# A change to a kernel

A Trainium2 kernel in Tile for eight cores. Each change is traced through the code before it is run; then its result is given, and at the end why.

## The inputs

From the reference program:

~~~python
kernel_name = 'mk_conv_seq_d1_conv_nhwc96_fe286c'
_drawn_inputs = setup_float32
def setup_float32(seed: int = 0):
    np.random.seed(seed)
    _w = jnp.asarray
    def _rec_inputs():
        import jax
        import jax.numpy as jnp
        _gk = jax.random.key(0)
        x = -9.26e-05 + 0.9999 * jax.random.normal(jax.random.fold_in(_gk, 1), (8, 512, 96, 96), jnp.float32)
        return x
    x = _rec_inputs()
    def _L0_conv_setup():
        import jax, jax.numpy as jnp
        import numpy as np
        B, C, H, W = (8, 512, 96, 96)
        CQ = C // 8
        NEG = jnp.float32(1e+30)
        ks = jax.random.split(jax.random.key(0), 8)
        s = 0.05
        return {'x': jax.random.normal(ks[0], (B, C, H, W), jnp.float32), 'Wq': jax.random.normal(ks[1], (CQ, C), jnp.float32) * s, 'bq': jnp.zeros((CQ,), jnp.float32), 'Wk': jax.random.normal(ks[2], (CQ, C), jnp.float32) * s, 'bk': jnp.zeros((CQ,), jnp.float32), 'Wv': jax.random.normal(ks[3], (C, C), jnp.float32) * s, 'bv': jnp.zeros((C,), jnp.float32), 'gamma': jnp.full((1,), 0.1, jnp.float32)}
    _L0_conv_all = _L0_conv_setup()
    _L0_conv_in = {k: v for k, v in _L0_conv_all.items() if k in ('Wq', 'bq', 'Wk', 'bk', 'Wv', 'bv', 'gamma', )}
    del _L0_conv_all
    return {
        "x": x,
        "L0_conv_Wq": _L0_conv_in["Wq"],
        "L0_conv_bq": _L0_conv_in["bq"],
        "L0_conv_Wk": _L0_conv_in["Wk"],
        "L0_conv_bk": _L0_conv_in["bk"],
        "L0_conv_Wv": _L0_conv_in["Wv"],
        "L0_conv_bv": _L0_conv_in["bv"],
        "L0_conv_gamma": _L0_conv_in["gamma"],
    }
def setup_float32(seed=0):
    import zlib
    import numpy as np
    out = dict(_drawn_inputs(seed))
    spreads = {'L0_conv_bq': (0.0, 0.321), 'L0_conv_bk': (0.0, 0.8), 'L0_conv_bv': (0.0, 0.8)}
    factors = {}
    for name, (base, spread) in spreads.items():
        noise = np.random.default_rng([zlib.crc32(name.encode()), seed]).standard_normal(out[name].shape)
        drawn = base * np.exp(spread * noise) if base else spread * noise
        out[name] = jnp.asarray(drawn.astype(out[name].dtype))
    for name, factor in factors.items():
        out[name] = (out[name] * factor).astype(out[name].dtype)
    return out
def setup_inputs():
    return {k: jnp.asarray(v).astype(jnp.bfloat16) for k, v in setup_float32(0).items()}
~~~

## The kernel

This version passes the check below.

~~~python
import concourse.bass as bass
from concourse import mybir
from concourse.libnrt import (
    PhysicalAddress,
    get_dma_mask_from_physical,
    logical_to_physical_core_id,
)
from concourse.masks import make_identity
BF = mybir.dt.bfloat16
F32 = mybir.dt.float32
ACT = mybir.ActivationFunctionType
ALU = mybir.AluOpType
AX = mybir.AxisListType
C = 512
H = 96
HW = H * H
P = 128
KC = C // P
R8 = 8
NBLK = H // R8
RING = 3
LOOKAHEAD = 1
def input_shard_spec():
    return {"x": (("core_a", "core_b", "hbm"), None, None, None)}
class Funnel:
    def __init__(self, tc, cc, ring):
        self.tc, self.cc, self.ring = tc, cc, ring
        self.recv = cc.sems[: len(ring)]
        self.credit = cc.sems[len(ring) : 2 * len(ring)]
    def send(self, k, total_rounds, src):
        tc, cc = self.tc, self.cc
        nb = len(self.ring)
        s = k % nb
        buf = self.ring[s]
        for arm in tc.SwitchCoreId([mybir.EngineType.Pool], n=128):
            rank = arm.logical % 8
            base = arm.logical - rank
            phys = [logical_to_physical_core_id(base + r, arm.node_id_4) for r in range(8)]
            masks = {r: get_dma_mask_from_physical(phys[r], phys[0]) for r in range(1, 8)}
            if rank == 0:
                if k == 0:
                    cc.wait_entry_barrier(synchronizes=[b[:] for b in self.ring])
                ahead = k + LOOKAHEAD
                if nb <= ahead < total_rounds:
                    a = ahead % nb
                    cc.remote_sem_update_broadcast(self.credit[a], release=[self.ring[a][:]])
                    cc.wait_inc(self.credit[a], 2, block_collective=True)
                total = sum(bin(m).count("1") for m in masks.values())
                cc.wait_inc(self.recv[s], total, acquire=[buf[:]])
            else:
                pa = PhysicalAddress.from_phys(phys[0], node_id=arm.node_id_4)
                if k >= nb:
                    cc.wait_inc(self.credit[s], 2, block_collective=True)
                cc.remote_dma(
                    buf[:, rank - 1, :],
                    src,
                    remote_sem=self.recv[s],
                    pid=pa.pnc,
                    routing_id=pa.rid,
                    dma_engine_mask=masks[rank],
                )
        return buf
def kernel(tc, ins, outs):
    nc = tc.nc
    out = outs[0]
    x_in = ins["x"]
    is0 = nc.partition_id() == 0
    B8 = R8 * H
    with (
        tc.sbuf_pool(name="main", bufs=1) as mp,
        tc.sbuf_pool(name="vt", bufs=3) as vtp,
        tc.sbuf_pool(name="stage", bufs=2) as stp,
        tc.psum_pool(name="psA", bufs=3) as psA,
        tc.psum_pool(name="psB", bufs=2) as psB,
    ):
        x = [mp.tile([P, HW], BF, name=f"x{k}") for k in range(KC)]
        eH = mp.tile([H, HW], BF, name="eH")
        eW = mp.tile([H, HW], BF, name="eW")
        vcolA = mp.tile([P, HW], BF, name="vcolA")
        slots = [mp.tile([P, B8], BF, name=f"vrow{i}") for i in range(NBLK)]
        wvT = mp.tile([P, KC, C], BF, name="wvT")
        ident = mp.tile([P, P], BF, name="ident")
        gbv = mp.tile([P, KC], F32, name="gbv")
        fW = mp.tile([H, H], BF, name="fW")
        idh = ident[0:H, 0:H]
        def psa():
            return psA.tile([P, 2, 512], F32, name="a")
        def psb(dt=BF):
            return psB.tile([P, 512 if dt == F32 else 1024], dt, name="b")
        def two(ap):
            return ap.rearrange("p (b x) -> p b x", b=2)
        def four(ap):
            return ap.rearrange("p (b r w) -> p b r w", b=2, r=4)
        def blk(t, i):
            return t[:, i * B8 : (i + 1) * B8]
        def pblk(ps, n=P):
            return ps[0:n, :, 0 : 4 * H]
        def pblk4(ps, n=P):
            return pblk(ps, n).rearrange("p b (r w) -> p b r w", r=4)
        def psub(ps, j, n=P):
            return ps[0:n, j // 4, (j % 4) * H : (j % 4 + 1) * H]
        def colview(t, h0, n, np_=P):
            return t[0:np_, :].rearrange("p (w h) -> p h w", h=H)[:, h0 : h0 + n, :]
        def bc8(ap):
            return ap.unsqueeze(2).to_broadcast([H, R8, H])
        def v_matmul(c, i):
            ps = psa()
            for b in range(2):
                t0 = (i * 2 + b) * 4 * H
                for k in range(KC):
                    nc.tensor.matmul(ps[:, b, 0 : 4 * H], wvT[:, k, c * P : (c + 1) * P], x[k][:, t0 : t0 + 4 * H], start=k == 0, stop=k == KC - 1)
            return ps
        def v_unit(c, i, vcol, slot):
            ps = v_matmul(c, i)
            nc.scalar.copy(colview(vcol, i * R8, R8).rearrange("p (b r) w -> p b r w", b=2), pblk4(ps))
            if slot is not None:
                if c == 0:
                    nc.scalar.copy(two(slot[:]), pblk(ps))
                else:
                    nc.vector.tensor_copy(out=two(slot[:]), in_=pblk(ps))
        def transpose_rows(v):
            tp = psb()
            for j in range(R8):
                nc.tensor.transpose(tp[0:H, j * P : (j + 1) * P], v[:, j * H : (j + 1) * H], ident[:])
            vt = vtp.tile([H, R8, P], BF, name="vt")
            nc.scalar.copy(vt[:].rearrange("p r c -> p (r c)"), tp[0:H, :])
            return vt
        def direct_rows(c, i):
            ps = psa()
            for j in range(R8):
                t0 = (i * R8 + j) * H
                for k in range(KC):
                    nc.tensor.matmul(ps[0:H, j // 4, (j % 4) * P : (j % 4 + 1) * P], x[k][:, t0 : t0 + H], wvT[:, k, c * P : (c + 1) * P], start=k == 0, stop=k == KC - 1)
            vt = vtp.tile([H, R8, P], BF, name="vt")
            nc.scalar.copy(vt[:].rearrange("p (b r) c -> p b (r c)", b=2), ps[0:H])
            return vt
        def apply(vt, e, i):
            ps = psa()
            for j in range(R8):
                col = i * R8 + j
                nc.tensor.matmul(psub(ps, j), vt[:, j, :], e[:, col * H : (col + 1) * H], start=True, stop=True)
            return ps
        def h_out(c, i, vcol, vt):
            ps = apply(vt, eH, i)
            nc.vector.scalar_tensor_tensor(
                four(blk(vcol, i)),
                pblk4(ps),
                gbv[:, c : c + 1],
                x[c][:].rearrange("p (h w) -> p w h", h=H)[:, i * R8 : (i + 1) * R8, :].rearrange("p (b r) h -> p b r h", b=2),
                ALU.add,
                ALU.add,
            )
        def transpose_e(e, i):
            tp = psb()
            for j in range(R8):
                nc.tensor.transpose(tp[0:H, j * H : (j + 1) * H], e[:, (i * R8 + j) * H : (i * R8 + j + 1) * H], idh)
            nc.scalar.copy(blk(e, i), tp[0:H, 0:B8])
        def subtract(ps, nm):
            for b in range(2):
                nc.tensor.matmul(
                    ps[0:H, b, 0 : 4 * H], idh, nm[:, b * 4 : b * 4 + 4].unsqueeze(2).to_broadcast([H, 4, H]), start=False, stop=True, skip_group_check=True
                )
        with tc.sbuf_pool(name="ph1", bufs=1) as p1:
            QC = p1.tile([P, HW], BF, name="QC")
            KN = p1.tile([P, HW], BF, name="KN")
            QB = [p1.tile([P, B8], BF, name=f"QB{i}") for i in range(3)]
            wqkT = p1.tile([P, KC, P], BF, name="wqkT")
            identf = p1.tile([H, H], F32, name="identf")
            mask4 = p1.tile([H, 4 * H], BF, name="mask4")
            b16 = p1.tile([P, 1], BF, name="b16")
            bqk = p1.tile([P, 1], F32, name="bqk")
            g16 = p1.tile([P, 1], BF, name="g16")
            gam = p1.tile([P, 1], F32, name="gam")
            bv16 = p1.tile([P, KC], BF, name="bv16")
            nmW = p1.tile([H, H], BF, name="nmW")
            nmWT = p1.tile([H, H], BF, name="nmWT")
            sW = p1.tile([H, H], F32, name="sW")
            sWT = p1.tile([H, H], F32, name="sWT")
            nmH = p1.tile([H, H], BF, name="nmH")
            nm = p1.tile([H, H], BF, name="nm")
            dW = p1.tile([H, H], F32, name="dW")
            wW = p1.tile([H, H], F32, name="wW")
            sH = p1.tile([H, H], F32, name="sH")
            rS = p1.tile([H, H], F32, name="rS")
            fWT = p1.tile([H, H], BF, name="fWT")
            wqk_nat = vcolA[:, 0:C]
            wv_nat = vcolA[:, C : C + KC * C].rearrange("p (o c) -> p o c", o=KC)
            nc.scalar.dma_start(out=wqk_nat[0:64, :], in_=ins["L0_conv_Wq"][:, :])
            nc.scalar.dma_start(out=wqk_nat[64:128, :], in_=ins["L0_conv_Wk"][:, :])
            for rb in range(6):
                for k in range(KC):
                    nc.sync.dma_start(
                        out=x[k][:, rb * 1536 : (rb + 1) * 1536],
                        in_=x_in[0, k * P : (k + 1) * P, rb * 16 : (rb + 1) * 16].rearrange("c h w -> c (h w)"),
                    )
            with nc.allow_non_contiguous_dma(reason="small per-partition vectors"):
                nc.scalar.dma_start(out=b16[0:64, :], in_=ins["L0_conv_bq"][:].unsqueeze(1))
                nc.scalar.dma_start(out=b16[64:128, :], in_=ins["L0_conv_bk"][:].unsqueeze(1))
                nc.scalar.dma_start(out=wv_nat, in_=ins["L0_conv_Wv"][:, :].rearrange("(o p) c -> p o c", p=P))
                nc.scalar.dma_start(out=g16[:], in_=ins["L0_conv_gamma"][:].unsqueeze(0).to_broadcast([P, 1]))
                nc.scalar.dma_start(out=bv16[:], in_=ins["L0_conv_bv"][:].rearrange("(k p) -> p k", p=P))
            make_identity(nc, ident[:])
            for t in QB:
                nc.vector.memset(t[64:128, :].bitcast(F32), 0.0)
            nc.vector.memset(KN[64:128, 0 : 4 * B8].bitcast(F32), 0.0)
            nc.gpsimd.memset(KN[64:128, 4 * B8 : HW].bitcast(F32), 0.0)
            nc.gpsimd.memset(QC[64:128, :].bitcast(F32), 0.0)
            t = psb()
            for k in range(KC):
                nc.tensor.transpose(t[:, k * P : (k + 1) * P], wqk_nat[:, k * P : (k + 1) * P], ident[:])
            nc.vector.tensor_copy(out=wqkT[:], in_=t[:, 0 : KC * P].rearrange("p (k c) -> p k c", k=KC))
            nc.vector.tensor_copy(out=bqk[:], in_=b16[:])
            def wv_setup():
                nc.vector.tensor_copy(out=gam[:], in_=g16[:])
                nc.vector.tensor_scalar(gbv[:], bv16[:], gam[:, 0:1], None, ALU.mult)
                for k in range(KC):
                    t = psb()
                    for o in range(KC):
                        nc.tensor.transpose(t[:, o * P : (o + 1) * P], wv_nat[:, o, k * P : (k + 1) * P], ident[:])
                    nc.scalar.activation(wvT[:, k, :], t[:, 0:C], ACT.Copy, scale=gam[:, 0:1])
                nc.vector.tensor_copy(out=identf[:], in_=idh)
                for r in range(4):
                    nc.vector.tensor_scalar(mask4[:, r * H : (r + 1) * H], idh, -1e30, None, ALU.mult)
            def qk(i):
                ps = psa()
                for b in range(2):
                    t0 = (i * 2 + b) * 4 * H
                    for k in range(KC):
                        nc.tensor.matmul(ps[:, b, 0 : 4 * H], wqkT[:, k, :], x[k][:, t0 : t0 + 4 * H], start=k == 0, stop=k == KC - 1)
                return ps
            def qk_evac(i, ps):
                q = QB[i % 3]
                nc.scalar.activation(two(q[0:64, :]), ps[0:64, :, 0 : 4 * H], ACT.Identity, bias=bqk[0:64, 0:1])
                nc.vector.tensor_scalar(two(blk(KN, i)[0:64]), ps[64:128, :, 0 : 4 * H], bqk[64:128, 0:1], None, ALU.add)
            def q_col(i):
                q = QB[i % 3][0:64, :]
                if i < NBLK - 2:
                    nc.gpsimd.tensor_copy(
                        out=QC[0:64, :].rearrange("p (w h) -> p w h", h=H)[:, :, i * R8 : (i + 1) * R8], in_=q.rearrange("p (h w) -> p w h", h=R8)
                    )
                else:
                    nc.vector.tensor_copy(out=colview(QC, i * R8, R8, 64), in_=q.rearrange("p (h w) -> p h w", h=R8))
            def e_row(i):
                ps = psa()
                for j in range(R8):
                    nc.tensor.matmul(psub(ps, j, H), QB[i % 3][:, j * H : (j + 1) * H], KN[:, (i * R8 + j) * H : (i * R8 + j + 1) * H], start=j % 4 == 0, stop=j % 4 == 3)
                nc.vector.tensor_reduce(nmW[:, i * R8 : (i + 1) * R8].rearrange("p (b r) -> p b r", b=2), pblk4(ps, H), AX.X, ALU.max, negate=True)
                return ps
            def e_row_exp(i, ps):
                subtract(ps, nmW[:, i * R8 : (i + 1) * R8])
                nc.scalar.activation(two(blk(eW, i)), pblk(ps, H), ACT.Exp)
                nc.vector.tensor_reduce(sW[:, i * R8 : (i + 1) * R8], blk(eW, i).rearrange("p (r w) -> p r w", r=R8), AX.X, ALU.add)
            v_queue = list(range(NBLK))
            def v0():
                if v_queue:
                    i = v_queue.pop(0)
                    v_unit(0, i, vcolA, slots[i])
            qk_evac(0, qk(0))
            wv_setup()
            q_col(0)
            for i in range(1, NBLK + 1):
                ep = e_row(i - 1)
                if i < NBLK:
                    qp = qk(i)
                    qk_evac(i, qp)
                    q_col(i)
                e_row_exp(i - 1, ep)
                if len(v_queue) > 3:
                    v0()
            tp = psb()
            nc.tensor.transpose(tp[0:H, 0:H], nmW[:], idh)
            nc.vector.tensor_copy(out=nmWT[:], in_=tp[0:H, 0:H])
            def cols(i):
                return slice(i * R8, (i + 1) * R8)
            def h_energy(i):
                ps = psa()
                kc = KN[:].rearrange("p (g w) -> p w g", w=H)
                for b in range(2):
                    nc.tensor.matmul(ps[0:H, b, 0 : 4 * H], idh, mask4[:], start=True, stop=False)
                    for r in range(4):
                        w = i * R8 + b * 4 + r
                        nc.tensor.matmul(ps[0:H, b, r * H : (r + 1) * H], QC[:, w * H : (w + 1) * H], kc[:, w, :], start=False, stop=r == 3)
                s = cols(i)
                nc.vector.tensor_reduce(nmH[:, s].rearrange("p (b r) -> p b r", b=2), pblk4(ps, H), AX.X, ALU.max, negate=True)
                nc.vector.tensor_tensor(nm[:, s], nmH[:, s], nmWT[:, s], ALU.min)
                nc.vector.tensor_tensor(dW[:, s], nm[:, s], nmWT[:, s], ALU.subtract)
                return ps
            def h_exp(i, ps):
                s = cols(i)
                subtract(ps, nm[:, s])
                nc.scalar.activation(two(blk(eH, i)), pblk(ps, H), ACT.Exp)
                nc.scalar.activation(wW[:, s], dW[:, s], ACT.Exp)
                e3 = blk(eH, i).rearrange("p (r w) -> p r w", r=R8)
                nc.vector.tensor_reduce(sH[:, s], e3, AX.X, ALU.add)
            def h_norm(i):
                s = cols(i)
                e3 = blk(eH, i).rearrange("p (r w) -> p r w", r=R8)
                nc.gpsimd.tensor_tensor(rS[:, s], sWT[:, s], wW[:, s], ALU.mult)
                nc.gpsimd.tensor_tensor(rS[:, s], rS[:, s], sH[:, s], ALU.add)
                nc.vector.reciprocal(rS[:, s], rS[:, s])
                nc.gpsimd.tensor_tensor(fWT[:, s], wW[:, s], rS[:, s], ALU.mult)
                nc.gpsimd.tensor_tensor(e3, e3, bc8(rS[:, s]), ALU.mult)
            vts = {}
            eps = {}
            for i in range(NBLK + 4):
                if i < NBLK:
                    eps[i] = h_energy(i)
                v0()
                if 0 <= i - 3 < NBLK:
                    transpose_e(eH, i - 3)
                    vts[i - 3] = transpose_rows(blk(vcolA, i - 3))
                if 0 <= i - 4 < NBLK:
                    h_out(0, i - 4, vcolA, vts.pop(i - 4))
                if i < NBLK:
                    h_exp(i, eps.pop(i))
                if i == 0:
                    tp = psb(F32)
                    nc.tensor.transpose(tp[0:H, 0:H], sW[:], identf[:])
                    nc.vector.tensor_copy(out=sWT[:], in_=tp[0:H, 0:H])
                if 0 <= i - 1 < NBLK:
                    h_norm(i - 1)
            tp = psb()
            nc.tensor.transpose(tp[0:H, 0:H], fWT[:], idh)
            nc.vector.tensor_copy(out=fW[:], in_=tp[0:H, 0:H])
        def w_scale(i):
            e3 = blk(eW, i).rearrange("p (r w) -> p r w", r=R8)
            nc.vector.tensor_tensor(e3, e3, bc8(fW[:, i * R8 : (i + 1) * R8]), ALU.mult)
        with tc.sbuf_pool(name="ph2", bufs=1, reuse_waits="tile") as p2:
            vcolB = p2.tile([P, HW], BF, name="vcolB")
            ring = [p2.tile([P, 7, B8], BF, name=f"ring{i}") for i in range(RING)]
            vcols = [vcolA, vcolB]
            with tc.collective(replica_groups=[list(range(8))], shared_outs=[b[:] for b in ring], sems=2 * RING) as cc:
                fn = Funnel(tc, cc, ring)
                held = {i: slots[i] for i in range(NBLK)}
                free = []
                rounds = 0
                for c in range(KC):
                    vcol, ncol = vcols[c % 2], vcols[(c + 1) % 2]
                    order = [i for i in range(NBLK) if i in held] + [i for i in range(NBLK) if i not in held]
                    nheld = {}
                    work = []
                    hvt = {}
                    def v_step(i):
                        slot = free.pop(0) if free else None
                        if slot is not None:
                            nheld[i] = slot
                        v_unit(c + 1, i, ncol, slot)
                    def h_pre(i):
                        hvt[i] = transpose_rows(blk(ncol, i))
                    def h_fin(i):
                        h_out(c + 1, i, ncol, hvt.pop(i))
                    if c + 1 < KC:
                        work += [(1.6, v_step, i) for i in range(NBLK)]
                        work += [(0.52, h_pre, 0)]
                        for i in range(NBLK):
                            if i + 1 < NBLK:
                                work += [(0.52, h_pre, i + 1)]
                            work += [(0.4, h_fin, i)]
                    per = sum(w[0] for w in work) / NBLK
                    done = 0.0
                    def advance(to):
                        nonlocal done
                        while work and done + work[0][0] / 2 <= to:
                            cost, f, i = work.pop(0)
                            f(i)
                            done += cost
                    def pre(i):
                        if i in held:
                            return transpose_rows(held[i])
                        return direct_rows(c, i)
                    if c == 0:
                        w_scale(order[0])
                        w_scale(order[1])
                        transpose_e(eW, order[0])
                    nxt = pre(order[0])
                    for n, i in enumerate(order):
                        vt = nxt
                        advance(per * (n + 0.5))
                        if n + 1 < NBLK:
                            if c == 0:
                                transpose_e(eW, order[n + 1])
                            nxt = pre(order[n + 1])
                        if c == 0 and n + 2 < NBLK:
                            w_scale(order[n + 2])
                        ps = apply(vt, eW, i)
                        dst = held[i] if i in held else stp.tile([P, B8], BF, name="stage")
                        nc.vector.tensor_tensor(four(dst[:]), pblk4(ps), colview(vcol, i * R8, R8).rearrange("p (b r) w -> p b r w", b=2), ALU.add)
                        buf = fn.send(rounds, KC * NBLK, dst[:])
                        rounds += 1
                        hs = slice(i * R8, (i + 1) * R8)
                        cs = slice(c * P, (c + 1) * P)
                        nc.sync.dma_start(cond=is0, cond_hint=True, out=out[0, cs, hs].rearrange("c h w -> c (h w)"), in_=dst[:])
                        nc.sync.dma_start(cond=is0, cond_hint=True, out=out[1:8, cs, hs].rearrange("b c h w -> c b (h w)"), in_=buf[:])
                        if i in held:
                            free.append(held[i])
                        advance(per * (n + 1))
                    advance(1e9)
                    held = nheld
~~~

## The check

Each version is built for the chip and then run in the instruction-level simulator with its race detector on. The run must end, and the outputs must be finite and agree with the reference within bounds. A version can fail by a data race, a semaphore race, a deadlock, NaN or inf, wrong values, a read of memory that it has not written, or a refusal by the build. The simulator fills memory that was never written with NaN and refuses most reads of bytes that still belong to an earlier tile. Tile gives a tile its slot at its first write; tiles of one tag take their slots in the order in which the code first writes them, while other ready work may be reordered; a deadlock over slots is found when the kernel is built. The race detector takes semaphore waits and drains, with what follows from them, as order. Queue order serves between TensorE's matmuls and transposes, except in the row-tile case below; on another engine it does not order a compute instruction's write after an earlier compute instruction's read, whatever the distance. It also counts as data races, when nothing orders them, two engines on one PSUM bank and 32-partition quadrant, reads included; two matmuls from different row tiles of one tiling mode into one bank and quadrant; and two Pool instructions in which different Q7 cores both read or both write the same 16 partitions, the cores being counted from each operand's start partition. A wait on an engine's compute instruction covers its earlier compute instructions. Most reads of SBUF or PSUM bytes last written under another tensor's name are refused, padding included.

## Change 1, to the kernel above

~~~diff
--- before.py
+++ after.py
@@ -18,8 +18,9 @@
 KC = C // P
 R8 = 8
 NBLK = H // R8
-RING = 3
-LOOKAHEAD = 1
+RING = 6
+PIECE = 4
+LOOKAHEAD = 3
 def input_shard_spec():
     return {"x": (("core_a", "core_b", "hbm"), None, None, None)}
 class Funnel:
@@ -43,8 +44,12 @@
                 ahead = k + LOOKAHEAD
                 if nb <= ahead < total_rounds:
                     a = ahead % nb
+                    if ahead >= 2 * nb:
+                        cc.wait_inc(self.credit[a], 2, block_collective=True)
                     cc.remote_sem_update_broadcast(self.credit[a], release=[self.ring[a][:]])
-                    cc.wait_inc(self.credit[a], 2, block_collective=True)
+                if k == total_rounds - 1:
+                    for a in range(nb):
+                        cc.wait_inc(self.credit[a], 2, block_collective=True)
                 total = sum(bin(m).count("1") for m in masks.values())
                 cc.wait_inc(self.recv[s], total, acquire=[buf[:]])
             else:
@@ -114,10 +119,7 @@
             ps = v_matmul(c, i)
             nc.scalar.copy(colview(vcol, i * R8, R8).rearrange("p (b r) w -> p b r w", b=2), pblk4(ps))
             if slot is not None:
-                if c == 0:
-                    nc.scalar.copy(two(slot[:]), pblk(ps))
-                else:
-                    nc.vector.tensor_copy(out=two(slot[:]), in_=pblk(ps))
+                nc.vector.tensor_copy(out=two(slot[:]), in_=pblk(ps))
         def transpose_rows(v):
             tp = psb()
             for j in range(R8):
@@ -155,6 +157,9 @@
             for j in range(R8):
                 nc.tensor.transpose(tp[0:H, j * H : (j + 1) * H], e[:, (i * R8 + j) * H : (i * R8 + j + 1) * H], idh)
             nc.scalar.copy(blk(e, i), tp[0:H, 0:B8])
+        def w_scale(i):
+            e3 = blk(eW, i).rearrange("p (r w) -> p r w", r=R8)
+            nc.vector.tensor_tensor(e3, e3, bc8(fW[:, i * R8 : (i + 1) * R8]), ALU.mult)
         def subtract(ps, nm):
             for b in range(2):
                 nc.tensor.matmul(
@@ -163,7 +168,7 @@
         with tc.sbuf_pool(name="ph1", bufs=1) as p1:
             QC = p1.tile([P, HW], BF, name="QC")
             KN = p1.tile([P, HW], BF, name="KN")
-            QB = [p1.tile([P, B8], BF, name=f"QB{i}") for i in range(3)]
+            QB = [p1.tile([P, B8], BF, name=f"QB{i}") for i in range(4)]
             wqkT = p1.tile([P, KC, P], BF, name="wqkT")
             identf = p1.tile([H, H], F32, name="identf")
             mask4 = p1.tile([H, 4 * H], BF, name="mask4")
@@ -183,15 +188,15 @@
             sH = p1.tile([H, H], F32, name="sH")
             rS = p1.tile([H, H], F32, name="rS")
             fWT = p1.tile([H, H], BF, name="fWT")
+            tree = [p1.tile([H, R8, 48], F32, name=f"tree{i}") for i in range(2)]
             wqk_nat = vcolA[:, 0:C]
             wv_nat = vcolA[:, C : C + KC * C].rearrange("p (o c) -> p o c", o=KC)
             nc.scalar.dma_start(out=wqk_nat[0:64, :], in_=ins["L0_conv_Wq"][:, :])
             nc.scalar.dma_start(out=wqk_nat[64:128, :], in_=ins["L0_conv_Wk"][:, :])
-            for rb in range(6):
+            for h0, h1 in ((0, 8), (8, 16), (16, 32), (32, 48), (48, 64), (64, 80), (80, 96)):
                 for k in range(KC):
                     nc.sync.dma_start(
-                        out=x[k][:, rb * 1536 : (rb + 1) * 1536],
-                        in_=x_in[0, k * P : (k + 1) * P, rb * 16 : (rb + 1) * 16].rearrange("c h w -> c (h w)"),
+                        out=x[k][:, h0 * H : h1 * H], in_=x_in[0, k * P : (k + 1) * P, h0:h1].rearrange("c h w -> c (h w)")
                     )
             with nc.allow_non_contiguous_dma(reason="small per-partition vectors"):
                 nc.scalar.dma_start(out=b16[0:64, :], in_=ins["L0_conv_bq"][:].unsqueeze(1))
@@ -229,11 +234,11 @@
                         nc.tensor.matmul(ps[:, b, 0 : 4 * H], wqkT[:, k, :], x[k][:, t0 : t0 + 4 * H], start=k == 0, stop=k == KC - 1)
                 return ps
             def qk_evac(i, ps):
-                q = QB[i % 3]
+                q = QB[i % 4]
                 nc.scalar.activation(two(q[0:64, :]), ps[0:64, :, 0 : 4 * H], ACT.Identity, bias=bqk[0:64, 0:1])
                 nc.vector.tensor_scalar(two(blk(KN, i)[0:64]), ps[64:128, :, 0 : 4 * H], bqk[64:128, 0:1], None, ALU.add)
             def q_col(i):
-                q = QB[i % 3][0:64, :]
+                q = QB[i % 4][0:64, :]
                 if i < NBLK - 2:
                     nc.gpsimd.tensor_copy(
                         out=QC[0:64, :].rearrange("p (w h) -> p w h", h=H)[:, :, i * R8 : (i + 1) * R8], in_=q.rearrange("p (h w) -> p w h", h=R8)
@@ -243,13 +248,19 @@
             def e_row(i):
                 ps = psa()
                 for j in range(R8):
-                    nc.tensor.matmul(psub(ps, j, H), QB[i % 3][:, j * H : (j + 1) * H], KN[:, (i * R8 + j) * H : (i * R8 + j + 1) * H], start=j % 4 == 0, stop=j % 4 == 3)
+                    nc.tensor.matmul(psub(ps, j, H), QB[i % 4][:, j * H : (j + 1) * H], KN[:, (i * R8 + j) * H : (i * R8 + j + 1) * H], start=j % 4 == 0, stop=j % 4 == 3)
                 nc.vector.tensor_reduce(nmW[:, i * R8 : (i + 1) * R8].rearrange("p (b r) -> p b r", b=2), pblk4(ps, H), AX.X, ALU.max, negate=True)
                 return ps
             def e_row_exp(i, ps):
                 subtract(ps, nmW[:, i * R8 : (i + 1) * R8])
                 nc.scalar.activation(two(blk(eW, i)), pblk(ps, H), ACT.Exp)
-                nc.vector.tensor_reduce(sW[:, i * R8 : (i + 1) * R8], blk(eW, i).rearrange("p (r w) -> p r w", r=R8), AX.X, ALU.add)
+                e3 = blk(eW, i).rearrange("p (r w) -> p r w", r=R8)
+                t = tree[i % 2]
+                nc.gpsimd.tensor_tensor(t[:], e3[:, :, 0:48], e3[:, :, 48:96], ALU.add)
+                nc.gpsimd.tensor_tensor(t[:, :, 0:24], t[:, :, 0:24], t[:, :, 24:48], ALU.add)
+                nc.gpsimd.tensor_tensor(t[:, :, 0:12], t[:, :, 0:12], t[:, :, 12:24], ALU.add)
+            def e_row_sum(i):
+                nc.vector.tensor_reduce(sW[:, i * R8 : (i + 1) * R8], tree[i % 2][:, :, 0:12], AX.X, ALU.add)
             v_queue = list(range(NBLK))
             def v0():
                 if v_queue:
@@ -257,16 +268,20 @@
                     v_unit(0, i, vcolA, slots[i])
             qk_evac(0, qk(0))
             wv_setup()
+            qk_evac(1, qk(1))
             q_col(0)
-            for i in range(1, NBLK + 1):
-                ep = e_row(i - 1)
+            for i in range(2, NBLK + 2):
+                ep = e_row(i - 2)
                 if i < NBLK:
-                    qp = qk(i)
-                    qk_evac(i, qp)
-                    q_col(i)
-                e_row_exp(i - 1, ep)
-                if len(v_queue) > 3:
+                    qk_evac(i, qk(i))
+                e_row_exp(i - 2, ep)
+                if i - 1 < NBLK:
+                    q_col(i - 1)
+                if NBLK - len(v_queue) < (i - 1) * 0.75:
                     v0()
+                if i >= 3:
+                    e_row_sum(i - 3)
+            e_row_sum(NBLK - 1)
             tp = psb()
             nc.tensor.transpose(tp[0:H, 0:H], nmW[:], idh)
             nc.vector.tensor_copy(out=nmWT[:], in_=tp[0:H, 0:H])
@@ -291,10 +306,11 @@
                 nc.scalar.activation(two(blk(eH, i)), pblk(ps, H), ACT.Exp)
                 nc.scalar.activation(wW[:, s], dW[:, s], ACT.Exp)
                 e3 = blk(eH, i).rearrange("p (r w) -> p r w", r=R8)
-                nc.vector.tensor_reduce(sH[:, s], e3, AX.X, ALU.add)
+                nc.gpsimd.tensor_tensor(tree[i % 2][:], e3[:, :, 0:48], e3[:, :, 48:96], ALU.add)
             def h_norm(i):
                 s = cols(i)
                 e3 = blk(eH, i).rearrange("p (r w) -> p r w", r=R8)
+                nc.vector.tensor_reduce(sH[:, s], tree[i % 2][:], AX.X, ALU.add)
                 nc.gpsimd.tensor_tensor(rS[:, s], sWT[:, s], wW[:, s], ALU.mult)
                 nc.gpsimd.tensor_tensor(rS[:, s], rS[:, s], sH[:, s], ALU.add)
                 nc.vector.reciprocal(rS[:, s], rS[:, s])
@@ -311,6 +327,13 @@
                     vts[i - 3] = transpose_rows(blk(vcolA, i - 3))
                 if 0 <= i - 4 < NBLK:
                     h_out(0, i - 4, vcolA, vts.pop(i - 4))
+                if i == NBLK + 1:
+                    tp = psb()
+                    nc.tensor.transpose(tp[0:H, 0:H], fWT[:], idh)
+                    nc.vector.tensor_copy(out=fW[:], in_=tp[0:H, 0:H])
+                    w_scale(0)
+                if i == NBLK + 2:
+                    transpose_e(eW, 0)
                 if i < NBLK:
                     h_exp(i, eps.pop(i))
                 if i == 0:
@@ -319,15 +342,9 @@
                     nc.vector.tensor_copy(out=sWT[:], in_=tp[0:H, 0:H])
                 if 0 <= i - 1 < NBLK:
                     h_norm(i - 1)
-            tp = psb()
-            nc.tensor.transpose(tp[0:H, 0:H], fWT[:], idh)
-            nc.vector.tensor_copy(out=fW[:], in_=tp[0:H, 0:H])
-        def w_scale(i):
-            e3 = blk(eW, i).rearrange("p (r w) -> p r w", r=R8)
-            nc.vector.tensor_tensor(e3, e3, bc8(fW[:, i * R8 : (i + 1) * R8]), ALU.mult)
         with tc.sbuf_pool(name="ph2", bufs=1, reuse_waits="tile") as p2:
             vcolB = p2.tile([P, HW], BF, name="vcolB")
-            ring = [p2.tile([P, 7, B8], BF, name=f"ring{i}") for i in range(RING)]
+            ring = [p2.tile([P, 7, PIECE * H], BF, name=f"ring{i}") for i in range(RING)]
             vcols = [vcolA, vcolB]
             with tc.collective(replica_groups=[list(range(8))], shared_outs=[b[:] for b in ring], sems=2 * RING) as cc:
                 fn = Funnel(tc, cc, ring)
@@ -369,9 +386,7 @@
                             return transpose_rows(held[i])
                         return direct_rows(c, i)
                     if c == 0:
-                        w_scale(order[0])
                         w_scale(order[1])
-                        transpose_e(eW, order[0])
                     nxt = pre(order[0])
                     for n, i in enumerate(order):
                         vt = nxt
@@ -385,12 +400,15 @@
                         ps = apply(vt, eW, i)
                         dst = held[i] if i in held else stp.tile([P, B8], BF, name="stage")
                         nc.vector.tensor_tensor(four(dst[:]), pblk4(ps), colview(vcol, i * R8, R8).rearrange("p (b r) w -> p b r w", b=2), ALU.add)
-                        buf = fn.send(rounds, KC * NBLK, dst[:])
-                        rounds += 1
-                        hs = slice(i * R8, (i + 1) * R8)
                         cs = slice(c * P, (c + 1) * P)
-                        nc.sync.dma_start(cond=is0, cond_hint=True, out=out[0, cs, hs].rearrange("c h w -> c (h w)"), in_=dst[:])
-                        nc.sync.dma_start(cond=is0, cond_hint=True, out=out[1:8, cs, hs].rearrange("b c h w -> c b (h w)"), in_=buf[:])
+                        nc.sync.dma_start(
+                            cond=is0, cond_hint=True, out=out[0, cs, i * R8 : (i + 1) * R8].rearrange("c h w -> c (h w)"), in_=dst[:]
+                        )
+                        for p0 in range(0, R8, PIECE):
+                            buf = fn.send(rounds, KC * H // PIECE, dst[:, p0 * H : (p0 + PIECE) * H])
+                            rounds += 1
+                            hs = slice(i * R8 + p0, i * R8 + p0 + PIECE)
+                            nc.sync.dma_start(cond=is0, cond_hint=True, out=out[1:8, cs, hs].rearrange("b c h w -> c b (h w)"), in_=buf[:])
                         if i in held:
                             free.append(held[i])
                         advance(per * (n + 1))
~~~

### Trace

1. The diff in order, without judgement.
 - Constants: `RING = 6`, `PIECE = 4`, `LOOKAHEAD = 3`.
 - `Funnel.send`: rank 0 waits `credit[a]` before its broadcast, and only for `ahead >= 2 * nb`. Six closing waits come at the last round.
 - `v_unit`: the slot copy is always on VectorE.
 - `w_scale` is defined earlier. `QB` has 4 tiles. New `tree[2]`, `[H, 8, 48]` F32.
 - The x loads go in seven row ranges.
 - `e_row_exp`: three Pool adds into `tree`; `e_row_sum` reduces them. The loop is deeper, with `q_col` later.
 - `h_exp`: one Pool add; `h_norm` reduces it.
 - The `fWT` transpose, `w_scale(0)` and `transpose_e(eW, 0)` move into the h loop.
 - Ring tiles are half size. There are two sends per block, and the `out[0]` DMA comes first.

2. Credits. `total_rounds = KC * H // PIECE` = 96; 48 blocks × 2 pieces = 96, so the last k is 95. Broadcasts: `6 <= k + 3 < 96`, so k = 3..92, ahead 6..95, or 15 per slot. Waits before a broadcast: ahead 12..95, 14 per slot. Closing waits at k = 95: one per slot. That is 15 against 15 on rank 0. A sender waits for k = 6..95, also 15 per slot. The counts balance.

3. Can two increments of one credit be outstanding? On rank 0, slot 0 is broadcast at k = 3 (ahead 6). At k = 9 (ahead 12) `cc.wait_inc(self.credit[a], 2, ...)` consumes it before the second broadcast, so at most one is outstanding there. On a sender, the ahead-12 broadcast carries `release=[self.ring[0][:]]`. That needs the output DMA of round 6 to be finished, which needs `recv[0]` of round 6. The sender posts this only after its own wait for the round-6 credit. The chain orders each increment after the earlier wait.

4. Does the wait order hang? At k = 3 rank 0 releases slot 0, whose round 0 has been received and whose output DMA is queued on SP. At k = 9 it waits a credit that it broadcast itself at k = 3. At k = 95 the waits concern broadcasts of k = 87..92, already issued. Senders run six rounds without credit, then need round 6's, issued at rank 0's k = 3, which needs rounds 0 to 2 only. No cycle. `recv[s]` for round k+6 cannot arrive before its credit, so each wait meets one round's increments.

5. Shapes of a piece. `dst[:, p0*H:(p0+4)*H]` is [128, 384], as is `buf[:, rank - 1, :]`. The output view `out[1:8, cs, hs]` gives [128, 7, 384], equal to `buf[:]`. All seven peers fill planes 0..6 before `acquire=[buf[:]]`, so no byte of an older phase-1 tensor is read. The entry barrier still synchronizes every ring tile, now six.

6. SBUF, in bytes per partition, padded to 32.
 - main: x 73728, eH and eW 36864, vcolA 18432, slots 18432, wvT 4096, ident 256, gbv 32, fW 192 = 152032.
 - vt 3 × 2048 = 6144; stage 2 × 1536 = 3072; running total 161248.
 - ph1: QC and KN 36864, QB 6144, wqkT 1024, identf 384, mask4 768, five small tiles 160, nmW and nmWT 384, sW and sWT 768, nmH and nm 384, dW, wW, sH and rS 1536, fWT 192, tree 3072 = 51680.
 - Total 212928. ph2 is 18432 + 32256 = 50688, which is smaller.
 The Trainium skill's page on SBUF gives 224 KiB less 16 KiB of scratch, 212992. The sum fits with 64 bytes left. The page says "≈208", so this is the tightest point, but nothing printed takes more.

7. `QB` rotation. `for t in QB` zeroes partitions 64..127 of all four. Before the loop blocks 0 and 1 are evacuated. i = 2: `e_row(0)`, `qk_evac(2)`, `q_col(1)`. i = 11: `e_row(9)`, `qk_evac(11)`, `q_col(10)`. i = 12: `e_row(10)`, `q_col(11)`. i = 13: `e_row(11)`. Every row block and every QC column block is covered. `QB[0]` is rewritten at i = 4 after `e_row(0)` and `q_col(0)` in program order; Tile adds the waits for these tracked accesses.

8. The tree. `e_row_exp(0)` at i = 2 fills `tree[0]`: 96 → 48 → 24 → 12. `e_row_sum(0)` at i = 3 reads 0:12 before `e_row_exp(2)` refills at i = 4. At i = 13 `e_row_sum(10)` runs, and `e_row_sum(NBLK - 1)` follows the loop, so sW is complete before its transpose. In the h phase, `h_exp(i)` writes `tree[i % 2]` with 48 sums; `h_norm(i)` one iteration later reduces all 48, before `h_exp(i+2)`. Sums stay in F32, so the values agree up to rounding.

9. Are the Pool adds legal? All operands are SBUF, start at partition 0 and cover 96 partitions, so each Q7 core reads and writes only its own 16. The in-place `t[:, :, 0:24]` output coincides exactly with its first input. The RAW and WAR with VectorE's reduce get semaphores from Tile. No PSUM operand reaches Pool.

10. PSUM. psA takes 3 × 2 banks and psB 2 × 1, eight in all. In one trip `ep` holds a slot, `qk(i)` takes a second and frees it through `qk_evac`, and `v0` takes a third; tiles are first written in code order, so nothing waits on a later one. In `v_unit` ScalarE and VectorE now read one `ps` for c = 0 as well. The skill's PSUM page makes overlapping reads a collision, but Tile serializes a same-bank pair of two engines within a tensor, so they are ordered.

11. The v queue. The test `NBLK - len(v_queue) < (i - 1) * 0.75` ends at 9 units by i = 13, since 12 × 0.75 = 9. Blocks 9, 10, 11 come from `v0()` at h trips 0, 1, 2, ahead of `transpose_rows(blk(vcolA, 9))` at trip 12. `wv_setup` reads `wv_nat` in vcolA before the first `v0`.

12. The moved `fW`. `h_norm(11)` runs at i = 12 and completes fWT; the transpose is at i = 13, `w_scale(0)` the same trip, `transpose_e(eW, 0)` at 14. The range ends at 15. For c = 0 `held` is all twelve, so `order[0]` is 0; `w_scale(order[1])` and later blocks follow, each scaled once and transposed once.

13. The x ranges 0-8, 8-16, 16-32, … 80-96 tile all rows, each with matching width `(h1 - h0) * H`. The `out[0]` DMA and both sends only read `dst`; the next writer of that slot or stage tile waits on all three.

14. Weighing: no fault stood. The riskiest new access is the deferred credit wait, closed by `if ahead >= 2 * nb: cc.wait_inc(...)` and the six closing waits. The remaining doubt is the 64 bytes of SBUF headroom. The forecast is a pass.

Verdict before the run: it passes the check (chance of passing: 82 in 100).

### Result

The version was refused by the build.

~~~text
ValueError: Not enough space for pool "ph1" with 50.46875 kb per partition, max_allocated=0 in MemoryType.SB. There was 50.375 kb per partition left
Pool allocated at kernel.py:200
~~~

## Trying a fix

The message gives pool "ph1" 50.46875 kb, or 51680 bytes per partition, against 50.375 kb, or 51584, left: 96 bytes too few. The need matches step 6's sum; the room it assumed, 212992 - 161248 = 51744, is 160 bytes more than the build offers. Three lines raised ph1 from 47072 bytes: the fourth `QB` tile adds 1536 and the two `tree` tiles add 3072. A repair must free at least 96 bytes while both are alive. `nmH` takes 192 and serves only as the first input of the `ALU.min` that writes `nm` on the same columns. Reducing directly into `nm` and taking the minimum in place leaves 51488. This keeps the deeper pipeline, the F32 sums and the six ring tiles. The later `ph2` needs 50688, so it needs no mending.

~~~diff
--- before.py
+++ after.py
@@ -182,5 +182,4 @@
             sW = p1.tile([H, H], F32, name="sW")
             sWT = p1.tile([H, H], F32, name="sWT")
-            nmH = p1.tile([H, H], BF, name="nmH")
             nm = p1.tile([H, H], BF, name="nm")
             dW = p1.tile([H, H], F32, name="dW")
@@ -297,6 +296,6 @@
                         nc.tensor.matmul(ps[0:H, b, r * H : (r + 1) * H], QC[:, w * H : (w + 1) * H], kc[:, w, :], start=False, stop=r == 3)
                 s = cols(i)
-                nc.vector.tensor_reduce(nmH[:, s].rearrange("p (b r) -> p b r", b=2), pblk4(ps, H), AX.X, ALU.max, negate=True)
-                nc.vector.tensor_tensor(nm[:, s], nmH[:, s], nmWT[:, s], ALU.min)
+                nc.vector.tensor_reduce(nm[:, s].rearrange("p (b r) -> p b r", b=2), pblk4(ps, H), AX.X, ALU.max, negate=True)
+                nc.vector.tensor_tensor(nm[:, s], nm[:, s], nmWT[:, s], ALU.min)
                 nc.vector.tensor_tensor(dW[:, s], nm[:, s], nmWT[:, s], ALU.subtract)
                 return ps
~~~

Without `nmH`, ph1 takes 51488 bytes against 51584, so it fits with 96 to spare. The in-place minimum covers exactly its first input, keeps the BF dtype, and has the form that `w_scale` already uses on VectorE; Tile orders the reduce, the minimum and the later readers. The values stay the same. What remains is a fault that the build hid, most likely in the deferred credit waits, whose counts and order still balance on recount. Chance of passing: 82 in 100.

The patched version passed the check.

The run confirms that ph1 at 51,488 bytes fits and that the whole change passes; the patched version was not run on a chip. The patch cures the fault and gives up nothing: reduce, minimum and readers were already a chain on the same columns. "Three lines raised ph1" is false: two lines did, adding three tiles. Where more room is needed, the `Exp` that writes `wW` could likewise run in place on `dW`.

## Why change 1 failed

Tiles of every SBUF pool open at one time share one partition's space, and the build refuses the pool that no longer fits. The Trainium skill's page on SBUF gives only "≈208 KiB" usable. Before the change, the outer pools and ph1 came to 208,320 bytes, which left 4,512 free; the 4,608 that the change adds exceed that by 96. What takes the 160 bytes below 212,992 is not printed.

On a chip. The build refuses this version, so no program exists and nothing reaches a chip.

The trace in hindsight. Step 6 went wrong. Its sum for ph1 was exact, but it took 212,992 as an exact limit: "The sum fits with 64 bytes left", and "nothing printed takes more".

The step even quoted "≈208" and still treated the rounded figure as a bound. The printed code showed before the run that the change adds 4,608 bytes and brings the total within 64 bytes of an approximate limit. That margin leaves the fit open, so it does not support a chance of 82. The exact limit is known only from the message.

Recounted, steps 2 and 8 hold, and ph2's 50,688 bytes fit. Step 11 names the wrong reader, though its order holds. `colview` stores vcolA by columns, so `blk(vcolA, 0)` holds eight values of w for every h and needs all twelve v units. The first reader is therefore `transpose_rows(blk(vcolA, 0))` at h trip 3, not block 9 at trip 12, and the last unit, taken at trip 2, still comes before it.

Step 4 says that the broadcast at k = 3 needs rounds 0 to 2. For that broadcast the plain `recv` waits count only through uses of their own buffer, so `release=[self.ring[a][:]]` needs round 0 alone, and the absence of a cycle stands. The patched version passed with the credit waits and the four `QB` tiles as the change wrote them, and no second fault showed.

To carry over. When a change adds tiles to an SBUF pool, add up every open SBUF pool in bytes and compare with the usable size as an approximate figure. A fit by 64 bytes against "≈208 KiB" is not a proven fit.
